# A change to a kernel

A Trainium2 kernel in raw Bass. Each change is traced through the code before it is run; then its result is given, and at the end why.

## The inputs

From the reference program:

~~~python
kernel_name = 'mk_lm_tower_d1_tok_ids512_r4_37d9fa'
~~~

The reference program's inputs, by name, type and shape:

~~~text
x: int32 [8, 1024]
L0_tok_emb_2: float32 [25000, 128]
L0_tok_emb_3: float32 [25000, 128]
L0_tok_emb_4: float32 [25000, 128]
L0_tok_proj_w: float32 [128, 384]
L0_tok_proj_b: float32 [128]
L0_attn_dw: float32 [128, 128, 3]
L0_attn_db: float32 [128]
L0_attn_wq_cr: float32 [128, 128]
L0_attn_bq_cr: float32 [128]
L0_attn_wk_cr: float32 [128, 128]
L0_attn_bk_cr: float32 [128]
L0_attn_wv_cr: float32 [128, 128]
L0_attn_bv_cr: float32 [128]
L0_attn_ln_cr_g: float32 [128]
L0_attn_ln_cr_b: float32 [128]
L0_attn_wq_d: float32 [128, 128]
L0_attn_bq_d: float32 [128]
L0_attn_wk_d: float32 [128, 128]
L0_attn_bk_d: float32 [128]
L0_attn_wv_d: float32 [128, 128]
L0_attn_bv_d: float32 [128]
L0_attn_ln_d_g: float32 [128]
L0_attn_ln_d_b: float32 [128]
L0_attn_wq_c: float32 [128, 128]
L0_attn_bq_c: float32 [128]
L0_attn_wk_c: float32 [128, 128]
L0_attn_bk_c: float32 [128]
L0_attn_wv_c: float32 [128, 128]
L0_attn_bv_c: float32 [128]
L0_attn_ln_c_g: float32 [128]
L0_attn_ln_c_b: float32 [128]
L0_attn_temp: float32 []
L0_attn_gw: float32 [3, 384]
L0_attn_gb: float32 [3]
L0_ffn_W_router: float32 [128, 32]
L0_ffn_b_router: float32 [32]
L0_ffn_W_up: float32 [8, 128, 341]
L0_ffn_b_up: float32 [8, 341]
L0_ffn_W_down: float32 [32, 341, 128]
L0_ffn_b_down: float32 [32, 128]
~~~

## The kernel

This version passes the check below. Parts that the changes do not touch are left out, as marked.

~~~python
from contextlib import ExitStack
import concourse.bass as bass
from concourse import mybir
ALU = mybir.AluOpType
ACT = mybir.ActivationFunctionType
AX_X = mybir.AxisListType.X
F32 = mybir.dt.float32
F32R = mybir.dt.float32r
BF16 = mybir.dt.bfloat16
I32 = mybir.dt.int32
F16 = mybir.dt.float16
B, S, C = 8, 1024, 128
P = 128
NT = S // P
TOK = B * S
TT = TOK // P
VOCAB = 25000
SD = S // 2
XODD = SD + 2
NE, GROUP = 32, 4
NG = NE // GROUP
DFF = 341
FC = 3
FP = (DFF + 1) // FC
TOPK = TOK // NE
HALVES = TOPK // P
LN_EPS = 1e-5
NORM_EPS = 1e-8
SCALE = 1.0 / float(C) ** 0.5
VW = 132
XW = C + NE
BR = 3
UNITS = NT * BR
CHUNKS = P // NE
SPLIT = 1152
EARLY = 5
STEP = 7
BITS = 30
WCOL, _at = {}, 0
for _name, _width in (("conv", 3 * C), ("q_cr", C), ("k_cr", C), ("q_d", C), ("k_d", C), ("qk_c", 2 * C),
                      ("v_cr", VW), ("v_d", VW), ("v_c", VW)):
    WCOL[_name] = (_at, _at + _width)
    _at += _width
WSPLIT = _at
for _name, _width in (("v_nat", 3 * C), ("proj", 3 * C), ("router", NE)):
    WCOL[_name] = (_at, _at + _width)
    _at += _width
WALL = _at
COL = dict(db=0, bq_cr=1, bk_cr=2, bq_d=3, bk_d=4, ln_g=5, ln_b=8, bv=11, gw=14)
NCOL = 23
ROW, _at = {}, 0
for _name, _width in (("proj_b", C), ("bqk_c", 2 * C), ("bv", 3 * C), ("ln_g", 3 * C), ("ln_b", 3 * C),
                      ("b_router", NE), ("gb", 3), ("temp", 1)):
    ROW[_name] = (_at, _at + _width)
    _at += _width
NROW = _at
CON, _at = {}, 0
for _name, _width in (("ident", P), ("same", P), ("upto", P), ("after", P), ("below", P), ("slot", TOPK),
                      ("slotcol", HALVES), ("slotmid", HALVES)):
    CON[_name] = (_at, _at + _width)
    _at += _width
NCON = _at
NEAR = 2 * P
WHO = dict(gram="av", xT="av", qk_raw="v", down="av", q_d="av", k_d="av", q_cr="av", k_cr="av", q_c="av", k_c="av",
           v_cr="v", v_dc="v", x2T="a", route="v", probT="a")
AHEAD_OF_LOOP = """gram0 gram1 gram2 gram3 gram4 gram5 gram6 xT0 k_d0 gram7 q_d0 qk_raw0 gram8 qk_raw1 q_cr0 v_dc0 v_dc1 v_dc2 v_dc3
    xT1 down0 k_d1 k_cr0 qk_raw2 qk_raw3 v_cr0 v_cr1"""
FIRST = ("v_dc4 v_dc5 | v_dc6 v_dc7", "k_c0 k_c1 | q_c0", "gram0+ | q_d1", "| gram1+", "q_cr1 | gram2+", "q_c1 | gram3+",
         "| gram4+", "gram5+ |", "gram6+ |", "| gram7+", "xT0+ | gram8+", "k_d0+ | qk_raw0+", "qk_raw1+ | v_dc0+",
         "| gram0++", "xT1+ |", "k_d1+ | qk_raw2+", "down0+ | qk_raw3+", "k_cr0+ | gram1++", "q_d0+ | v_cr0+",
         "v_cr1+ | v_dc1+", "k_c0+ | gram2++", "k_c1+ | v_dc2+ v_dc3+", "x2T0 q_c0+ | v_dc4+ gram3++",
         "q_cr0+ route0 | v_dc5+ gram4++")
SECOND = ("v_dc6 | v_dc7", "q_d1 | gram5+", "q_cr1 | q_c1", "xT0+ |", "gram6+ | v_dc0+", "k_d0+ | v_dc1+",
          "gram7+ | v_dc2+", "qk_raw0+ | v_dc3+", "| gram8+", "x2T1- | qk_raw1+", "| route1-", "| gram0++", "xT1+ |",
          "k_d1+ | qk_raw2+", "down0+ | qk_raw3+", "k_cr0+ | gram1++", "q_d0+ | v_cr0+", "q_cr0+ | gram2++",
          "k_c0+ | v_cr1+", "k_c1+ | v_dc4+", "q_c0+ | gram3++", "gram4++ | v_dc5+", "x2T0 | v_dc6+", "gram5++ v_dc7+ | route0")
STEADY = ("q_d1 | xT0+", "q_c1 | q_cr1", "k_d0+ | v_dc0+", "gram6+ | v_dc1+", "qk_raw0+ | v_dc2+", "gram7+ | v_dc3+",
          "qk_raw1+ |", "gram8+ |", "|", "x2T1- |", "xT1+ | route1-", "k_d1+ | qk_raw2+", "down0+ | qk_raw3+",
          "k_cr0+ | q_d0+", "q_cr0+ | v_cr0+", "v_cr1+ | gram0++", "k_c0+ | gram1++", "k_c1+ | v_dc4+", "q_c0+ | gram2++",
          "gram3++ | v_dc5+", "gram4++ | v_dc6+", "x2T0 | v_dc7+", "gram5++ | route0", "|")
LAST = tuple(line + extra for line, extra in zip(STEADY, ("",) * 4 + (" probT0", "", " probT1", "", " probT2") + ("",) * 15))
DRAIN = ("|", "|", "|", "probT3- |", "|", "x2T1- |", "route1- |", "|", "x2T2- |", "route2- |")
def named(word, b):
    bare = word.rstrip("+-")
    return bare[:-1], b + word.count("+") - word.count("-"), int(bare[-1])
N = B * UNITS
TAIL = 14
ITEMS = [named(word, 0) for word in AHEAD_OF_LOOP.split()]
PRE = len(ITEMS)
BANK = [k % 4 for k in range(PRE)]
PLACED = {}
for _b in range(B + 1):
    for _i, _line in enumerate(DRAIN if _b == B else LAST if _b == B - 1 else FIRST if _b == 0 else SECOND if _b == 1 else STEADY):
        for _where, _part in enumerate(_line.split("|")):
            _kept = [n for n in (named(word, _b) for word in _part.split()) if 0 <= n[1] < B]
            PLACED[_b * UNITS + _i, _where] = range(len(ITEMS), len(ITEMS) + len(_kept))
            ITEMS += _kept
AT = {item: k for k, item in enumerate(ITEMS)}
SLOT_OF = {ITEMS[k]: s for (s, _), ks in PLACED.items() for k in ks}
A_COUNT, V_COUNT = [0], [0]
for _name, _s, _j in ITEMS:
    A_COUNT.append(A_COUNT[-1] + ("a" in WHO[_name] and (_name, _j) != ("gram", NT)))
    V_COUNT.append(V_COUNT[-1] + ("v" in WHO[_name] and (_name, _j) != ("gram", 0)))
def a_done(*item):
    return A_COUNT[AT[item] + 1]
def v_done(*item):
    return V_COUNT[AT[item] + 1]
def routed(s, j):
    return range(*((0, 4), (4, 7 if s == B - 1 else 8), (7, 8))[j])
def items_at(s):
    return (*PLACED.get((s, 0), ()), *PLACED.get((s, 1), ()))
PARTS = NT * (2 * BR - 1)
def part(i, half=None):
    t, br = i // BR, i % BR
    return t * (2 * BR - 1) + max(2 * br - 1, 0) + ((1 if br else 0) if half is None else half) + 1
UNIT_LONG = 4.9
USED_AT = dict(first=1.5, half0=2.2, half1=2.6, second=4.8)
HELD = dict(item=2.7, half=1.7)
BEFORE, TURNED_ON, _last, _free = {}, {}, {BANK[k]: k for k in range(PRE)}, [0.0, 0.0, 0.0]
for k in range(4, PRE):
    BEFORE[k] = k - 4
for _s in range(N + TAIL):
    _turns = [(_s - 1, half) for half in range(2 if (_s - 1) % BR else 1)] if 0 <= _s - 1 < N else []
    _users = [(k, "first") for k in PLACED.get((_s, 0), ())] + [(_turn, f"half{_turn[1]}") for _turn in _turns]
    for _user, _where in _users + [(k, "second") for k in PLACED.get((_s, 1), ())]:
        _ring = min(range(3), key=lambda j: _free[j])
        _start = max(_s * UNIT_LONG + USED_AT[_where], _free[_ring])
        _free[_ring] = _start + HELD["item" if isinstance(_user, int) else "half"]
        BEFORE[_user] = _last[_ring]
        _last[_ring] = _user
        if isinstance(_user, int):
            BANK.append(_ring)
        else:
            TURNED_ON[_user] = _ring
def build_program(nc, x_tok, emb, weights, cols, rows, consts, cand_bits, w_up, b_up, w_down, out):
    table = nc.dram_tensor("token_table", (TOK, XW), F32, kind="Internal").ap()
    with ExitStack() as ctx:
        def sb(name, shape, dt=F32):
            return ctx.enter_context(nc.sbuf_tensor(name, shape, dt))
        def sem(name):
            return ctx.enter_context(nc.semaphore(name))
        attn = ExitStack()
        def asb(name, shape, dt=F32):
            return attn.enter_context(nc.sbuf_tensor(name, shape, dt))
        scores = ctx.enter_context(nc.psum_tensor("scores", [P, 4 * 512], F32))
        turned = ctx.enter_context(nc.psum_tensor("turned", [P, 2 * 512], F32))
        mixed = ctx.enter_context(nc.psum_tensor("mixed", [P, 2 * 512], F32))
        con = sb("con", [P, NEAR])
# ... lines 149 to 218 left out
        gate_r = asb("gate_r", [P, 2, 3])
# ... lines 220 to 269 left out
        gate_r_ok = sem("gate_r_ok")
        scale_ok = sem("scale_ok")
        u_ok = sem("u_ok")
        z_g = sem("z_g")
        h1_ok = sem("h1_ok")
# ... lines 275 to 292 left out
        def R(name):
            return row[:, ROW[name][0]:ROW[name][1]]
# ... lines 295 to 314 left out
        def _(sp):
# ... lines 316 to 326 left out
            for b in range(B):
                for half in range(2):
                    t = b * NT + half * 4
                    sp.wait_ge(h1_ok, t + 4)
# ... lines 331 to 334 left out
        def _(pe):
# ... lines 336 to 476 left out
            def score(n):
                b, i = divmod(n, UNITS)
                t, br = i // BR, i % BR
                if n >= 2:
                    pe.wait_ge(exped, n - 1)
                if t == 0:
                    pe.wait_ge(item_v, max(v_done(("q_cr", "q_d", "q_c")[br], b, 0),
                                           *(v_done(("k_cr", "k_d", "k_c")[br], b, half) for half in range(1 if br == 0 else 2))))
                if t == NT // 2:
                    pe.wait_ge(item_v, v_done(("q_cr", "q_d", "q_c")[br], b, 1))
                lhs = q_hi[br][:, t * P:(t + 1) * P], q_lo[br][:, t * P:(t + 1) * P]
                for half in range(1 if br == 0 else 2):
                    at = (n % 2) * S + half * 512
                    last = product(scores[:, at:at + 512], lhs, (k_hi[b % 2][br][:, half * 512:(half + 1) * 512],
                                                                 k_lo[b % 2][br][:, half * 512:(half + 1) * 512]))
# ... lines 492 to 500 left out
            def mix(n, half):
                b, i = divmod(n, UNITS)
                t, br = i // BR, i % BR
                pe.wait_ge(pT_ok, b * PARTS + part(i, half))
                if half == 0:
# ... lines 506 to 510 left out
                    if t == 0:
                        pe.wait_ge(item_v, max(v_done("v_cr", b, 1), v_done("v_cr", b, 0)) if br == 0 else
                                   max(v_done("v_dc", b, j) for j in range(NT)))
                last_half = half == (0 if br == 0 else 1)
                for j in range(half * 4, half * 4 + 4):
                    vals = v0[b % 2][:, j, :] if br == 0 else v12[b % 2][:, j, br - 1, :]
# ... lines 517 to 524 left out
            for s in range(N + TAIL):
                if s < N:
# ... lines 527 to 529 left out
                if 0 <= s - 1 < N:
                    turn(s - 1, 0)
                if 0 <= s - 1 < N and (s - 1) % BR:
                    turn(s - 1, 1)
                if 0 <= s - 2 < N:
                    mix(s - 2, 0)
                if 0 <= s - 2 < N and (s - 2) % BR:
# ... lines 537 to 540 left out
        def _(dve):
            def setup():
# ... lines 543 to 547 left out
                for i in range(BR):
                    step(dve.tensor_scalar(gate_w[:, 3 * i:3 * i + 3], col[:, COL["gw"] + 3 * i:COL["gw"] + 3 * i + 3],
                                           col[:, COL["ln_g"] + i:COL["ln_g"] + i + 1], None, ALU.mult))
# ... lines 551 to 560 left out
                step(dve.tensor_scalar(inv_temp[:], R("temp"), 0.01, None, ALU.max))
                for name in ("q_cr", "q_d"):
                    dve.tensor_scalar(W(name), W(name), SCALE, None, ALU.mult)
                    last = dve.tensor_scalar(col[:, COL["b" + name]:COL["b" + name] + 1],
                                             col[:, COL["b" + name]:COL["b" + name] + 1], SCALE, None, ALU.mult)
# ... lines 566 to 570 left out
                for i, name in enumerate(("v_cr", "v_d", "v_c")):
                    dve.tensor_reduce(v_mean[:, i:i + 1], W(name, 0, C), AX_X, ALU.add, negate=True)
                    last = dve.tensor_reduce(v_mean[:, BR + i:BR + i + 1], R("bv")[:, i * C:(i + 1) * C], AX_X, ALU.add,
# ... lines 574 to 576 left out
                step(dve.tensor_scalar(v_mean[:], v_mean[:], 1.0 / C, None, ALU.mult))
                dve.wait_ge(setup_v, 11)
                for i, name in enumerate(("v_cr", "v_d", "v_c")):
                    dve.tensor_scalar(W(name, 0, C), W(name, 0, C), v_mean[:, i:i + 1], None, ALU.add)
                    dve.tensor_scalar(bias_row[:, i * VW:i * VW + C], R("bv")[:, i * C:(i + 1) * C],
# ... lines 582 to 587 left out
                for m in range(2):
                    last = dve.tensor_tensor(logit9[:, m, :, BR:BR + 1], bank(3)[:, 0:3].unsqueeze(2), R("gb").unsqueeze(2), ALU.add)
# ... lines 590 to 594 left out
            def hashes():
# ... lines 596 to 602 left out
                def modulo(v, quot, quot_i):
                    step(dve.tensor_scalar(quot, v, 1.0 / VOCAB, None, ALU.mult))
                    step(dve.tensor_copy(quot_i, quot))
                    step(dve.tensor_copy(quot, quot_i))
                    step(dve.scalar_tensor_tensor(out=v, in0=quot, scalar=-float(VOCAB), in1=v,
                                                  op0=ALU.mult, op1=ALU.add))
                    step(dve.tensor_scalar(quot, v, 0.0, float(VOCAB), ALU.is_lt, ALU.mult))
                    step(dve.tensor_tensor(v, v, quot, ALU.add))
                    step(dve.tensor_scalar(quot, v, float(VOCAB), -float(VOCAB), ALU.is_ge, ALU.mult))
                    step(dve.tensor_tensor(v, v, quot, ALU.add))
                def longer(g, n):
                    step(dve.scalar_tensor_tensor(out=hashed[:, g, 0:n], in0=(hashed[:, g - 1, 0:n] if g else xw[:, 0:n]),
                                                  scalar=64.0, in1=xw[:, g + 1:g + 1 + n], op0=ALU.mult, op1=ALU.add))
# ... lines 616 to 638 left out
            def token(k, s, t):
# ... lines 640 to 642 left out
                if s >= 2:
                    dve.wait_ge(h1_ok, (s - 2) * NT + t + 1)
                at = h[:, (s % 2) * NT + t, :]
                dve.tensor_tensor(at, item_bank(k)[:, 3 * P:4 * P], R("proj_b"), ALU.add).then_inc(item_v, 1)
# ... lines 647 to 652 left out
            def cos_scale(s):
# ... lines 654 to 656 left out
                dve.tensor_scalar(inv_norm[:, 0:2 * NT:2], inv_norm[:, 0:2 * NT:2], inv_temp[:, 0:1], None,
                                  ALU.mult).then_inc(norm_v, 1)
                dve.wait_ge(norm_v, s * 2 + 2)
                for half in range(2):
                    part_qk = qk_raw[:, half * 4:half * 4 + 4, :].rearrange("p t (w c) -> p (t w) c", c=C)
                    dve.tensor_tensor(part_qk, part_qk, inv_norm[:, half * 8:half * 8 + 8].unsqueeze(2).to_broadcast([P, 8, C]),
                                      ALU.mult).then_inc(qk_ready, 1)
            def route_logits(k, s, j):
# ... lines 665 to 668 left out
                dve.tensor_tensor(r_log[:, 0:m, :], item_bank(k)[:, 0:m * NE].rearrange("p (t e) -> p t e", e=NE),
                                  R("b_router").unsqueeze(1).to_broadcast([P, m, NE]), ALU.add).then_inc(item_v, 1)
# ... lines 671 to 675 left out
            def route_probs(s, j):
# ... lines 677 to 683 left out
                dve.tensor_tensor(prob[:, s * NT + t0:s * NT + t0 + m, :], r_exp[:, 0:m, :], inverse, ALU.mult).then_inc(route_v, 1)
                dve.tensor_tensor(trow[:, t0:t0 + m, C:XW], r_exp[:, 0:m, :], inverse, ALU.mult).then_inc(prob_ok, 1)
            def evict(k):
# ... lines 687 to 691 left out
                    low(k, xT_half(xT_lo, j), by_parity(item_bank(k)), xT_half(xT_hi, j))
                elif name == "down":
                    low_bias(k, down_lo[:], item_bank(k), col[:, COL["db"]:COL["db"] + 1], down_hi[:])
                elif name in ("q_cr", "q_d"):
                    br = ("q_cr", "q_d").index(name)
                    low_bias(k, by_parity(q_lo[br][:, at]), from_parity(item_bank(k)), col[:, COL["b" + name]:COL["b" + name] + 1],
                             by_parity(q_hi[br][:, at]))
                elif name in ("k_cr", "k_d"):
                    br = ("k_cr", "k_d").index(name)
                    low_bias(k, k_lo[s % 2][br][:, at], item_bank(k), col[:, COL["b" + name]:COL["b" + name] + 1], k_hi[s % 2][br][:, at])
                elif name == "q_c":
                    low(k, by_parity(q_lo[2][:, at]), from_parity(item_bank(k)), by_parity(q_hi[2][:, at]))
                elif name == "k_c":
                    low(k, k_lo[s % 2][2][:, at], item_bank(k), k_hi[s % 2][2][:, at])
                elif name == "v_cr":
                    add_bias(k, v0[s % 2][:, 2 * j:2 * j + 2, :], item_bank(k)[:, 0:2 * VW].rearrange("p (t c) -> p t c", c=VW),
                             bias_row[:, 0:VW].unsqueeze(1).to_broadcast([P, 2, VW]))
                elif name == "v_dc":
                    add_bias(k, v12[s % 2][:, j, :, :].rearrange("p i c -> p (i c)"), item_bank(k)[:, 0:2 * VW], bias_row[:, VW:3 * VW])
                elif name == "qk_raw":
                    add_bias(k, qk_raw[:, 2 * j:2 * j + 2, :], item_bank(k).rearrange("p (t c) -> p t c", c=2 * C),
                             R("bqk_c").unsqueeze(1).to_broadcast([P, 2, 2 * C]))
                elif name == "route":
                    route_logits(k, s, j)
            def maxima(n):
                width = SD if n % BR == 0 else S
                dve.wait_ge(scored, n + 1)
                dve.tensor_reduce(neg_max[:, n % 4:n % 4 + 1], scores[:, (n % 2) * S:(n % 2) * S + width], AX_X,
                                  ALU.max, negate=True).then_inc(maxed, 1)
            def output(n):
                t, br = n // BR, n % BR
                dve.wait_ge(pv_done, n + 1)
                dve.tensor_copy(o[:, t % 4, br, :], mixed[:, 0:VW]).then_inc(o_ok, 1)
            def tile_stats(n):
                m = n % 2
                dve.wait_ge(o_ok, BR * n + BR)
                for br in range(BR):
                    last = dve.bn_stats(st[:, m, br, :], o[:, n % 4, br, 0:C])
                last.then_inc(o_stats, 1)
                dve.wait_ge(o_stats, n + 1)
                dve.nop(nofuse=True)
                for br in range(BR):
                    last = dve.bn_aggr(mv[:, m, br, :], st[:, m, br, :])
                last.then_inc(o_mv, 1)
            def tile_gate_logits(n):
                m = n % 2
                dve.wait_ge(rstd_ok, n + 1)
                dve.tensor_tensor(logit9[:, m, :, 0:BR], o[:, n % 4, :, C:C + 3].rearrange("p i g -> p g i"),
                                  rstd[:, m, :].unsqueeze(1).to_broadcast([P, 3, BR]), ALU.mult).then_inc(logit_c, 1)
                dve.wait_ge(logit_c, n * 2 + 1)
                dve.tensor_reduce(logit[:, m, :], logit9[:, m, :, :], AX_X, ALU.add).then_inc(logit_c, 1)
                dve.wait_ge(logit_c, n * 2 + 2)
                dve.tensor_reduce(logit_nm[:, m:m + 1], logit[:, m, :], AX_X, ALU.max, negate=True).then_inc(logit_ok, 1)
            def tile_gate(n):
                m = n % 2
                dve.wait_ge(gate_ok, n + 1)
                dve.reciprocal(gate_inv[:, m:m + 1], gate_sum[:, m:m + 1]).then_inc(gate_c, 1)
                dve.wait_ge(gate_c, n + 1)
# ... lines 750 to 763 stand in the diff
                dve.bn_stats(st2[:, m, :], h1[:, n % NT, :]).then_inc(st2_ok, 1)
                dve.wait_ge(st2_ok, n + 1)
                dve.nop(nofuse=True)
                dve.bn_aggr(mv2[:, m, :], st2[:, m, :]).then_inc(mv2_ok, 1)
            hashes()
            setup()
            for k in range(PRE):
                evict(k)
# ... lines 772 to 783 stand in the diff
                    tile_h1_stats((s - 9) // BR)
                if s % BR == 0 and 0 <= s - 6 < N:
# ... lines 786 to 791 stand in the diff
                            route_probs(*ITEMS[k][1:])
                for k in items_at(s + 1):
                    name, seq, j = ITEMS[k]
                    if name == "k_c" and j == 0:
                        cos_scale(seq)
        @block.scalar
        def _(act):
            def high(k, dst, src, bias=0.0):
                act.wait_ge(item_full, k + 1)
                act.activation(dst, src, ACT.Identity, bias=bias).then_inc(item_a, 1)
            def gram_copy(k, t):
                act.wait_ge(item_full, k + 1)
                src, dst = item_bank(k)[:, 0:3 * P].rearrange("p (g t) -> p g t", t=P), gramT_of(t)
                for g0, g1, at in (((0, 2, slice(1, P)), (2, 3, slice(2, P))) if t == 0 else
                                   ((0, 1, slice(0, P)), (1, 3, slice(0, P - 1))) if t == NT - 1 else
                                   ((0, 3, slice(0, P)),)):
                    last = act.activation(dst[:, g0:g1, at], src[:, g0:g1, at], ACT.Identity)
                last.then_inc(item_a, 1)
            def norm_squares(s, i):
                act.wait_ge(item_v, v_done("qk_raw", s, i))
                for t in (2 * i, 2 * i + 1):
                    for which in range(2):
                        last = act.activation(square[:, t, which * C:(which + 1) * C], qk_raw[:, t, which * C:(which + 1) * C],
                                              ACT.Square, accum_out=norm[:, 2 * t + which:2 * t + which + 1])
                    last.then_inc(sq_ready, 1)
            def evict(k):
                name, s, j = ITEMS[k]
                at = slice(j * 512, j * 512 + 512)
                if name == "gram" and j < NT:
                    gram_copy(k, j)
                elif name == "xT":
                    high(k, xT_half(xT_hi, j), by_parity(item_bank(k)))
                elif name == "down":
                    high(k, down_hi[:], item_bank(k), col[:, COL["db"]:COL["db"] + 1])
                elif name in ("q_cr", "q_d"):
                    high(k, by_parity(q_hi[("q_cr", "q_d").index(name)][:, at]), from_parity(item_bank(k)), col[:, COL["b" + name]:COL["b" + name] + 1])
                elif name in ("k_cr", "k_d"):
                    high(k, k_hi[s % 2][("k_cr", "k_d").index(name)][:, at], item_bank(k), col[:, COL["b" + name]:COL["b" + name] + 1])
                elif name == "q_c":
                    high(k, by_parity(q_hi[2][:, at]), from_parity(item_bank(k)))
                elif name == "k_c":
                    high(k, k_hi[s % 2][2][:, at], item_bank(k))
                elif name == "x2T":
                    tiles = routed(s, j)
                    act.wait_ge(item_full, k + 1)
                    act.activation(x2T[:, tiles[0] % 4 * P:(tiles[-1] % 4 + 1) * P], item_bank(k)[:, 0:len(tiles) * P],
                                   ACT.Identity).then_inc(item_a, 1)
                elif name == "probT":
                    m = min(512, (TT // CHUNKS - 1) * P - j * 512)
                    act.wait_ge(item_full, k + 1)
                    act.wait_ge(pv_done, (B - 1) * UNITS)
                    act.activation(probT[:, j * 512:j * 512 + m], item_bank(k)[:, 0:m], ACT.Identity).then_inc(item_a, 1)
            def route_exp(s, j):
                m = len(routed(s, j))
                act.wait_ge(route_v, (s * 2 + j) * 5 + 2)
                act.activation(r_exp[:, 0:m, :], r_sub[:, 0:m, :], ACT.Exp).then_inc(route_e, 1)
            def tile_gate_exp(n):
                m = n % 2
                act.wait_ge(logit_ok, n + 1)
                act.activation(gate_e[:, m, :], logit[:, m, :], ACT.Exp, bias=logit_nm[:, m:m + 1],
                               accum_out=gate_sum[:, m:m + 1]).then_inc(gate_ok, 1)
            def exponent(n):
                t, br = n // BR, n % BR
                b, i = divmod(n, UNITS)
                width = SD if br == 0 else S
                act.wait_ge(maxed, n + 1)
                if n >= 2:
                    act.wait_ge(turn_done, (n - 2) // UNITS * PARTS + part((n - 2) % UNITS))
                act.activation(probs[:, n % 2, 0:width], scores[:, (n % 2) * S:(n % 2) * S + width], ACT.Exp,
                               bias=neg_max[:, n % 4:n % 4 + 1],
                               accum_out=exp_sum[:, t % 4, br:br + 1]).then_inc(exped, 1)
            def keep_turned(n, half):
                b, i = divmod(n, UNITS)
                if n >= 2 and half == 0:
                    act.wait_ge(pv_done, n - 1)
                act.wait_ge(turn_done, b * PARTS + part(i, half))
                act.activation(pT[:, n % 2, half * 512:half * 512 + 512], shared_bank(TURNED_ON[n, half]), ACT.Identity).then_inc(pT_ok, 1)
            def normalise(s, half):
                act.wait_ge(ln1_rstd, s * 2 + half + 1)
                for t in range(half * 4, half * 4 + 4):
                    act.activation(xn[:, t, :], h[:, (s % 2) * NT + t, :], ACT.Identity, bias=shift1[:, t:t + 1],
                                   scale=rstd1[:, t:t + 1]).then_inc(x_ready, 1)
            def tile_x2(n):
                m, t, b = n % 2, n % NT, n // NT
                if t % 4 == 0 and b > 0:
                    act.wait_ge(row_stored[t // 4], b * 16)
                act.wait_ge(rstd2_ok, n + 1)
                act.activation(trow[:, t, 0:C], h1[:, t, :], ACT.Identity, bias=shift2[:, m:m + 1],
                               scale=rstd2[:, m:m + 1]).then_inc(x2_ok, 1)
            act.wait_ge(loaded, 64)
            act.wait_ge(weights_ready, 1)
            for k in range(PRE):
                evict(k)
                if ITEMS[k] == ("gram", 0, 6):
                    normalise(0, 0)
                if ITEMS[k] == ("q_cr", 0, 0):
                    normalise(0, 1)
                if ITEMS[k][0] == "qk_raw":
                    norm_squares(0, ITEMS[k][2])
            for s in range(N + TAIL):
                for k in PLACED.get((s - 1, 1), ()):
                    evict(k)
                if s % BR == 1 and 0 <= s - 7 < N:
                    tile_gate_exp((s - 7) // BR)
                for where in range(2):
                    for k in PLACED.get((s - 1 - where, where), ()):
                        if ITEMS[k][0] == "route":
                            route_exp(*ITEMS[k][1:])
                if s % BR == 2 and 0 <= s - 11 < N:
                    tile_x2((s - 11) // BR)
                for k in PLACED.get((s, 0), ()):
                    evict(k)
                if 0 <= s - 1 < N:
                    keep_turned(s - 1, 0)
                if s < N:
                    exponent(s)
                if 0 <= s - 1 < N and (s - 1) % BR:
                    keep_turned(s - 1, 1)
                for k in (*PLACED.get((s - 1, 1), ()), *PLACED.get((s, 0), ())):
                    if ITEMS[k][0] == "qk_raw":
                        norm_squares(*ITEMS[k][1:])
                for k in items_at(s + 2):
                    if ITEMS[k][0] == "xT":
                        normalise(*ITEMS[k][1:])
        @block.gpsimd
        def _(pool):
            def gathers(s, t):
                if t >= 4:
                    pool.wait_ge(item_full, AT["gram", s, t - 4] + 1)
                elif s > 0:
                    pool.wait_ge(item_full, AT["gram", s - 1, t + 4] + 1)
                for g in range(3):
                    pool.indirect_dma_start(gram[:, t % 4, g, :], None, emb[g],
                                            bass.IndirectOffsetOnAxis(ap=ids[:, s, t, g:g + 1], axis=0)
                                            ).then_inc(gathered[t % 4], 16)
            def token_rstd(s, half):
                part = rstd1[:, half * 4:half * 4 + 4]
                pool.wait_ge(ln1_mv, s * NT + half * 4 + 4)
                pool.nop(nofuse=True)
                move = shift1[:, half * 4:half * 4 + 4]
                pool.tensor_scalar(move, mv1[:, half * 4:half * 4 + 4, 0], -1.0, None, ALU.mult)
                pool.tensor_scalar(part, mv1[:, half * 4:half * 4 + 4, 1], LN_EPS, None, ALU.add).then_inc(ln1_g, 1)
                pool.wait_ge(ln1_g, s * 4 + half * 2 + 1)
                pool.tensor_tensor(part, part, m_half[:, 0:4], ALU.pow).then_inc(ln1_g, 1)
                pool.wait_ge(ln1_g, s * 4 + half * 2 + 2)
                pool.tensor_tensor(move, move, part, ALU.mult).then_inc(ln1_rstd, 1)
            def cos_norm(s):
                pool.wait_ge(sq_ready, s * NT + NT)
                pool.tensor_tensor(norm[:], norm[:], p_half[:], ALU.pow).then_inc(norm_g, 1)
                pool.wait_ge(norm_g, s * 2 + 1)
                pool.nop(nofuse=True)
                pool.tensor_scalar(norm[:], norm[:], NORM_EPS, None, ALU.add).then_inc(norm_g, 1)
            def tile_rstd(n):
                m = n % 2
                pool.wait_ge(exped, BR * n + BR)
                s = exp_sum[:, n % 4, :]
                pool.tensor_tensor(sum_sq[:, m, :], s, s, ALU.mult).then_inc(rstd_g, 1)
                pool.wait_ge(rstd_g, n * 3 + 1)
                pool.nop(nofuse=True)
                pool.tensor_scalar(var_eps[:, m, :], sum_sq[:, m, :], LN_EPS, None, ALU.mult).then_inc(rstd_g, 1)
                pool.wait_ge(rstd_g, n * 3 + 2)
                pool.wait_ge(o_mv, n + 1)
                pool.tensor_tensor(var_eps[:, m, :], var_eps[:, m, :], mv[:, m, :, 1], ALU.add).then_inc(rstd_g, 1)
                pool.wait_ge(rstd_g, n * 3 + 3)
                pool.tensor_tensor(rstd[:, m, :], var_eps[:, m, :], m_half[:, 0:BR], ALU.pow).then_inc(rstd_ok, 1)
            def tile_sum(n):
                m, t, b = n % 2, n % NT, n // NT
                pool.wait_ge(scale_ok, n + 1)
                pool.tensor_tensor(zb[:, m, :, :], R("ln_b").rearrange("p (i c) -> p i c", c=C),
                                   gate[:, m, :].unsqueeze(2).to_broadcast([P, BR, C]), ALU.mult).then_inc(z_g, 1)
# ... lines 962 to 968 stand in the diff
                pool.wait_ge(z_g, n * 4 + 4)
                if t % 4 == 0 and b > 0:
                    pool.wait_ge(h1_stored[t // 4], b * 16)
                pool.tensor_tensor(h1[:, t, :], u[:, m, 0, :], u[:, m, 2, :], ALU.add).then_inc(h1_ok, 1)
            def tile_rstd2(n):
                m = n % 2
                pool.wait_ge(mv2_ok, n + 1)
                if n >= 2:
                    pool.wait_ge(x2_ok, n - 1)
                pool.tensor_scalar(shift2[:, m:m + 1], mv2[:, m, 0:1], -1.0, None, ALU.mult)
                pool.tensor_scalar(ve2[:, m:m + 1], mv2[:, m, 1:2], LN_EPS, None, ALU.add).then_inc(ve2_ok, 1)
                pool.wait_ge(ve2_ok, n + 1)
                pool.tensor_tensor(rstd2[:, m:m + 1], ve2[:, m:m + 1], m_half[:, 0:1], ALU.pow).then_inc(pow2_ok, 1)
                pool.wait_ge(pow2_ok, n + 1)
                pool.tensor_tensor(shift2[:, m:m + 1], shift2[:, m:m + 1], rstd2[:, m:m + 1], ALU.mult).then_inc(rstd2_ok, 1)
            pool.memset(xwi[:], 0).then_inc(setup_g, 1)
            pool.memset(wide[:], 0.0).then_inc(setup_g, 1)
            pool.memset(mean_w[:], 1.0 / C).then_inc(setup_g, 1)
            pool.memset(m_half[:], -0.5).then_inc(setup_g, 1)
            pool.memset(p_half[:], 0.5).then_inc(setup_g, 1)
            pool.memset(xT_hi[:, SD:XODD].bitcast(F32), 0.0)
            pool.memset(xT_lo[:, SD:XODD].bitcast(F32), 0.0).then_inc(setup_g, 1)
            pool.memset(gramT[:, 0, :, 0:1], 0.0)
            pool.memset(gramT[:, 0, 2, 1:2], 0.0)
            pool.memset(gramT[:, 3, 1:3, P - 1:P], 0.0).then_inc(setup_g, 1)
            pool.wait_ge(setup_g, 7)
            pool.wait_ge(ids_ready, 2)
            for t in range(NT):
                gathers(0, t)
                if t == 6:
                    token_rstd(0, 0)
            token_rstd(0, 1)
            cos_norm(0)
            for s in (2, 3):
                for k in items_at(s):
# ... lines 1004 to 1013 stand in the diff
                    name, seq, j = ITEMS[k]
                    if name == "xT":
                        token_rstd(seq, j)
                    if name == "k_c" and j == 0:
                        cos_norm(seq)
                for k in items_at(s + 4):
                    name, seq, j = ITEMS[k]
                    if name == "gram" and j < NT:
                        gathers(seq, j)
        first_part.__exit__(None, None, None)
        attn.close()
        experts(nc, ctx, consts, con, prob, probT, (bits_i, bits_x, bits_in), (*h1_stored, *row_stored), scores, turned, mixed, table,
                w_up, b_up, w_down, out)
def experts(nc, ctx, consts, con, prob, probT, bits, stored, scores, turned, mixed, table, w_up, b_up, w_down, out):
    CT = TT // CHUNKS
    RW = P + 2
    GE = 8
    GROUPS = NE // GE
    OUT_OF_REACH = 2.0 * TOK
    def sb(name, shape, dt=F32):
        return ctx.enter_context(nc.sbuf_tensor(name, shape, dt))
    def sem(name):
        return ctx.enter_context(nc.semaphore(name))
    far = sb("far", [P, NCON - NEAR])
    far_in = sem("far_in")
    def K(name):
        lo, hi = CON[name]
        return con[:, lo:hi] if hi <= NEAR else far[:, lo - NEAR:hi - NEAR]
    ident = K("ident")
    less_one = sb("less_one", [P, P], F16)
    less_two = sb("less_two", [P, P], F16)
    fours = sb("fours", [NE + 1, P], F16)
    limits = sb("limits", [NE + 1, 2], F16)
    bits_i, bits_x, bits_in = bits
    odd = sb("odd", [P, CT * P - SPLIT])
    below = sb("below", [P, CT * P], BF16)
    below_a = sb("below_a", [P, CT * P - SPLIT], BF16)
    count = sb("count", [P, 1], F16)
    count_a = sb("count_a", [P, 1], F16)
    cand = sb("cand", [P, 1], I32)
    if_kept = sb("if_kept", [P, 1], I32)
    if_dropped = sb("if_dropped", [P, 1], I32)
    thr = sb("thr", [P, NE])
    ones_bf = sb("ones_bf", [P, P], BF16)
    upto_bf = sb("upto_bf", [P, P], BF16)
    after_bf = sb("after_bf", [P, P], BF16)
    below_bf = sb("below_bf", [P, P], BF16)
    slot_bf = sb("slot_bf", [P, TOPK], BF16)
    over = sb("over", [P, TT, NE], BF16)
    tie = sb("tie", [P, TT, NE], BF16)
    reach_bf = sb("reach_bf", [P, TT, NE], BF16)
    far_down = sb("far_down", [P, P], BF16)
    earlier = sb("earlier", [TT, TT, GE], BF16)
    tile_sums = sb("tile_sums", [TT, GROUPS, 2, GE], BF16)
    ties_before = sb("ties_before", [TT, GROUPS, TT, GE], BF16)
    chosen = sb("chosen", [P, TT + 1, NE], BF16)
    ranks = sb("ranks", [TT, NE, RW], BF16)
    before = sb("before", [TT, NE])
    reached = sb("reached", [TT, NE, TOPK], BF16)
    less = sb("less", [P, NE * HALVES, P], BF16)
# ... lines 1074 to 1300 left out
    def _(dve):
# ... lines 1302 to 1346 left out
        def count_before(g):
            dve.wait_ge(made, 6)
            dve.wait_ge(sums_a, g + 1)
            dve.tensor_tensor(ties_before[:, g, :, :], earlier[:],
                              tile_sums[:, g, 1, :].unsqueeze(1).to_broadcast([TT, TT, GE]), ALU.mult).then_inc(ties_ok, 1)
        def choose(g):
# ... lines 1353 to 1357 left out
            dve.scalar_tensor_tensor(out=chosen[:, 1:TT + 1, at], in0=place_bank(g).rearrange("p (t e) -> p t e", e=GE),
                                     scalar=float(TOPK), in1=reach_bf[:, :, at], op0=ALU.is_le, op1=ALU.mult
# ... lines 1360 to 1375 left out
        def find_rows(g):
# ... lines 1377 to 1388 left out
            dve.tensor_scalar(second, second, 0.5, P / 2.0, ALU.mult, ALU.add)
            at = slice(e0 * HALVES, e1 * HALVES)
            dve.tensor_scalar(slot_f[:, at], tile_no[:, at], float(P), -float(P), ALU.mult, ALU.add).then_inc(slots_v, 1)
# ... lines 1392 to 1406 left out
        def weigh(e):
# ... lines 1408 to 1410 left out
            for half in range(HALVES):
                last = dve.tensor_scalar(yw[:, e % EB, half, :],
                                         down_bank[:, half * C:(half + 1) * C],
                                         xg[:, e % XB, half, C + e:C + e + 1], None, ALU.mult)
# ... lines 1415 to 1535 left out
def kernel(**inputs):
# ... lines 1537 to 1545 left out
    for br in ("cr", "d", "c"):
        parts += [a(f"wv_{br}").T, zero3]
    parts += [a(f"wv_{br}") for br in ("cr", "d", "c")]
# ... lines 1549 to 1582 left out
~~~

## The check

Each version is built for the chip and then run in the instruction-level simulator with its race detector on. The run must end, and the outputs must be finite and agree with the reference within bounds. A version can fail by a data race, a semaphore race, a deadlock, NaN or inf, wrong values, a read of memory that it has not written, or a refusal by the build. The simulator fills memory that was never written with NaN and refuses most reads of bytes that still belong to an earlier tile. The race detector takes semaphore waits and drains, with what follows from them, as order. Queue order serves between TensorE's matmuls and transposes, except in the row-tile case below; on another engine it does not order a compute instruction's write after an earlier compute instruction's read, whatever the distance. It also counts as data races, when nothing orders them, two engines on one PSUM bank and 32-partition quadrant, reads included; two matmuls from different row tiles of one tiling mode into one bank and quadrant; and two Pool instructions in which different Q7 cores both read or both write the same 16 partitions, the cores being counted from each operand's start partition. A wait on an engine's compute instruction covers its earlier compute instructions. Most reads of SBUF or PSUM bytes last written under another tensor's name are refused, padding included.

## Change 1, to the kernel above

~~~diff
--- before.py
+++ after.py
@@ -750,14 +750,15 @@
                 dve.scalar_tensor_tensor(out=gate_r[:, m, :], in0=gate_e[:, m, :], scalar=gate_inv[:, m:m + 1],
                                          in1=rstd[:, m, :], op0=ALU.mult, op1=ALU.mult).then_inc(gate_r_ok, 1)
                 dve.tensor_scalar(gate[:, m, :], gate_e[:, m, :], gate_inv[:, m:m + 1], None, ALU.mult).then_inc(scale_ok, 1)
-                dve.wait_ge(gate_r_ok, n + 1)
-                if n >= 2:
-                    dve.wait_ge(h1_ok, n - 1)
-                for br in range(BR):
-                    last = dve.scalar_tensor_tensor(out=u[:, m, br, :], in0=o[:, n % 4, br, 0:C],
-                                                    scalar=gate_r[:, m, br:br + 1], in1=R("ln_g")[:, br * C:(br + 1) * C],
-                                                    op0=ALU.mult, op1=ALU.mult)
-                last.then_inc(u_ok, 1)
+            def tile_gain(n, br):
+                m = n % 2
+                if br == 0:
+                    dve.wait_ge(gate_r_ok, n + 1)
+                    if n >= 2:
+                        dve.wait_ge(h1_ok, n - 1)
+                dve.scalar_tensor_tensor(out=u[:, m, br, :], in0=o[:, n % 4, br, 0:C],
+                                         scalar=gate_r[:, m, br:br + 1], in1=R("ln_g")[:, br * C:(br + 1) * C],
+                                         op0=ALU.mult, op1=ALU.mult).then_inc(u_ok, 1)
             def tile_h1_stats(n):
                 m = n % 2
                 dve.wait_ge(h1_ok, n + 1)
@@ -772,12 +773,12 @@
             for s in range(N + TAIL):
                 if 0 <= s - 3 < N:
                     output(s - 3)
-                if s % BR == 2 and 0 <= s - 5 < N:
-                    tile_stats((s - 5) // BR)
                 for k in PLACED.get((s - 1, 1), ()):
                     evict(k)
                 if s < N:
                     maxima(s)
+                if s % BR == 2 and 0 <= s - 5 < N:
+                    tile_stats((s - 5) // BR)
                 for k in PLACED.get((s, 0), ()):
                     evict(k)
                 if s % BR == 0 and 0 <= s - 9 < N:
@@ -786,6 +787,10 @@
                     tile_gate_logits((s - 6) // BR)
                 if s % BR == 1 and 0 <= s - 7 < N:
                     tile_gate((s - 7) // BR)
+                    tile_gain((s - 7) // BR, 0)
+                    tile_gain((s - 7) // BR, 1)
+                if s % BR == 2 and 0 <= s - 8 < N:
+                    tile_gain((s - 8) // BR, 2)
                 for where in range(2):
                     for k in PLACED.get((s - 1 - where, where), ()):
                         if ITEMS[k][0] == "route":
@@ -962,7 +967,7 @@
                 pool.wait_ge(z_g, n * 4 + 1)
                 pool.tensor_tensor(zb[:, m, 0, :], zb[:, m, 0, :], h[:, (b % 2) * NT + t, :], ALU.add).then_inc(z_g, 1)
                 pool.wait_ge(z_g, n * 4 + 2)
-                pool.wait_ge(u_ok, n + 1)
+                pool.wait_ge(u_ok, n * BR + BR)
                 pool.tensor_tensor(u[:, m, :, :], u[:, m, :, :], zb[:, m, :, :], ALU.add).then_inc(z_g, 1)
                 pool.wait_ge(z_g, n * 4 + 3)
                 pool.tensor_tensor(u[:, m, 0, :], u[:, m, 0, :], u[:, m, 1, :], ALU.add).then_inc(z_g, 1)
@@ -1004,10 +1009,10 @@
                     if ITEMS[k][0] == "gram":
                         gathers(*ITEMS[k][1:])
             for s in range(N + TAIL):
+                if s % BR == 2 and 0 <= s - 5 < N:
+                    tile_rstd((s - 5) // BR)
                 if s % BR == 2 and 0 <= s - 8 < N:
                     tile_sum((s - 8) // BR)
-                if s % BR == 2 and 0 <= s - 5 < N:
-                    tile_rstd((s - 5) // BR)
                 if s % BR == 1 and 0 <= s - 10 < N:
                     tile_rstd2((s - 10) // BR)
                 for k in items_at(s + 2):
~~~

### Trace

1. The diff, hunk by hunk.
- Hunk 1 (DVE) cuts the three `u` writes out of `tile_gate` into `tile_gain(n, br)`. The waits on `gate_r_ok` and `h1_ok` stay under `br == 0`, and each write now increments `u_ok`. Buffers: `u[:, m, br]`, `o[:, n % 4, br]`, `gate_r[:, m]`.
- Hunk 2 (DVE) moves `tile_stats` from after `output` to after `maxima(s)`. It touches `st`, `mv`, `o_stats`, `o_mv`.
- Hunk 3 (DVE) calls gains 0 and 1 at s = 3n+7 and gain 2 at s = 3n+8.
- Hunk 4 (Pool) changes the wait from `u_ok >= n + 1` to `n * BR + BR`.
- Hunk 5 (Pool) puts `tile_rstd` before `tile_sum` when s % 3 == 2.

2. Does the count of `u_ok` match? Tile 0 gives 1, 2 at s = 7 and 3 at s = 8, and Pool waits for 3. Tile 30 brings it from 90 to 93, wait 93. Tile 63 ends at 192, wait 63*3+3 = 192. All increments come from one engine in tile order: gain (n,2) at 3n+8 precedes gain (n+1,0) at 3n+10. Reaching 3n+3 therefore needs all three writes of tile n. The last gain is at s = 197, and the loop runs to 205. No other printed line uses `u_ok`.

3. Is each `u` write ordered after the old readers? The buffer has two slots. Gain (n,0) waits `h1_ok >= n-1`, which is the completion of tile n-2's final `h1` add; that add comes behind Pool's `z_g` waits for the earlier adds. Gains 1 and 2 issue on DVE after that wait, so they inherit it. For n = 0 and 1 the slots are fresh. Pool's in-place add on `u` starts only after `u_ok` covers all three parts, so gain 2 cannot collide with it.

4. Is `gate_r` visible to gain 2, one slot later? It is written by `tile_gate(n)` with `gate_r_ok`, and gain 0 waits `gate_r_ok >= n + 1`; gain 2 comes later in the same stream. The Trainium skill's vector page warns that the DVE drain is not enough for a same-engine read after write; here a semaphore wait stands between. The `o` reads were ordered by `dve.wait_ge(o_ok, BR * n + BR)` in `tile_stats(n)`, at s = 3n+5.

5. Write after read on DVE: queue order does not count, so two overwrites matter.
- `gate_r[:, m]` is rewritten by `tile_gate(n+2)` at s = 3n+13. Gain 2's read is at 3n+8. `tile_h1_stats(n)` at 3n+9 waits `h1_ok >= n + 1`, which follows Pool's wait on `u_ok` 3n+3. Ordered.
- `o[:, n % 4]` is rewritten from `output(3n+12)` at s = 3n+15, after the same wait. Ordered.

6. `tile_stats` later in the slot. At s = 3n+5 its waits used to stand ahead of `evict` and `maxima(s)`. What do those write? `maxima` writes `neg_max[n % 4]`, whose old reader is ACT; `scored` follows PE's `wait_ge(exped, n - 1)`, which covers unit n-2, hence n-4. The visible evictions write `xT_lo`, `down_lo`, `k_lo`, `q_lo`, `v0`, `v12`, `qk_raw`. The helpers `low` and `add_bias`, part of `token` and `route_logits` are left out, and nothing is claimed on their waits. For `st[:, m]`, the old read is `bn_aggr(n-2)`; Pool waited `o_mv` for it, then gave `rstd_ok`, which DVE waited in `tile_gate_logits(n-2)` at s = 3n. The same chain covers Pool's read of `mv`. These do not depend on where in slot 3n+5 the statistics stand.

7. Pool swap: does `tile_rstd(n)` at s = 3n+5 now overwrite `rstd[:, m]` before DVE has read tile n-2's? Earlier `tile_sum(n-1)` stood in front, with `scale_ok >= n`. Now the last Pool wait of that kind is in `tile_sum(n-2)` at s = 3n+2: `scale_ok >= n-1`, which is tile n-2's `gate` write. The `gate_r` instruction reading `rstd[:, m]` stands just before it, and the logits reading it stand before that; a wait covers earlier instructions. Example n = 2, s = 11: tile_sum(0) at s = 8 waited `scale_ok >= 1`. Exactly one tile of slack was needed and it is there.
The same wait follows DVE's `rstd_ok` wait for n-2, so Pool's own old reads of `sum_sq` and `var_eps` in that slot are finished as well. n = 0 and 1 have no earlier user.

8. Neighbours of the swap. `tile_sum(n-1)` writes `zb[:, m]`, last read by tile n-3's `u` add, behind `z_g` (n-3)*4+3, already waited. It shares nothing with `tile_rstd(n)`. All operands are full-height from partition 0, so each Q7 core keeps its partitions.

9. Deadlock over the swap? Pool at 3n+5 waits `o_mv >= n+1` before it can give `h1` of tile n-1. DVE must reach `tile_stats(n)` without needing that. `tile_h1_stats(n-1)` is at 3n+6, later. Gain (n-1,0) at 3n+4 needs only tile n-3. `maxima(3n+5)` needs `score`, which needs `exped` of two units back. Gain (n-1,2) comes at 3n+5 after `tile_stats(n)`, with no Pool wait of its own. First trip, s = 5: `tile_rstd(0)` alone. Last: `tile_rstd(63)` at 194, then `tile_sum(62)`.

10. `token` waits `h1_ok >= (s-2)*NT + t + 1`. Tile t of block b needs DVE slot 24b+3t+8, taking `gram j` as token j-1.
STEADY: gram4++ (t=3) is evicted at 20, needs 17; gram5++ (t=4) at 22, needs 20; gram6 (t=5) at 27, needs 23; gram7 at 29, needs 26; gram8 at 31, needs 29. SECOND: gram5+ at 26 against 20, gram8+ at 33 against 29, gram4++ at 21 against 17, gram5++ at 23 against 20. FIRST: gram4++ at 24 against 17. The smallest margin is two slots.

11. Other paths back into Pool. An `xT` item at s needs `token_rstd` at Pool slot s-2, which now may stand behind gain 2 at DVE slot s-2. Of PE's slot s-2, DVE at s-2 needs only `scored` and the bank of (s-2,0); ACT's `normalise` wait sits at the end of its slot s-2, after its own evictions and exponent. `cos_scale` stands at the end of DVE slot s, after the gain, and needs Pool slot s-1. `tile_gate_logits(n)` at 3n+6 needs only `tile_rstd(n)`, which is now earlier. No cycle closes.

12. Operands: `tile_gain` uses the same `scalar_tensor_tensor`, pointer scalar and shapes as before. Arithmetic is unchanged, so values stay.

13. Weighing: no fault found on the printed lines. The riskiest new access is Pool's earlier overwrite of `rstd[:, m]`, closed by `pool.wait_ge(scale_ok, n + 1)` in the previous slot's `tile_sum`. The remaining doubt is in left-out helpers that might have leaned on the waits of `tile_stats`. A pass is forecast.

Verdict before the run: it passes the check (chance of passing: 88 in 100).

### Result

The version passed the check. It also gave the right result on a Trainium2 chip.

## Why change 1 passed

A near version deadlocked:

~~~text
DeadlockException: Deadlock detected!
simulate(): machine quiescent with 11 timeline(s) still parked — deadlock:
  Core 0: DVE waits for PL, PL waits for DVE.
  The program has branches, so an instruction said to be still to come may never run.
  Core 0: DVE is stuck at I-8815 (TensorTensor, kernel.py:646): h1_ok (Sem146) is 20 and must be >= 21. PL I-14822 (TensorTensor, kernel.py:975) would add 1, but comes 3 instructions after I-14817, where PL is stuck; 43 more instructions would add to it.
[cut]
~~~

From that version to this one (the hunks that bear on the fault; one other is left out):

~~~diff
--- before.py
+++ after.py
@@ -69,21 +69,21 @@
          "| gram4+", "gram5+ |", "gram6+ |", "| gram7+", "xT0+ | gram8+", "k_d0+ | qk_raw0+", "qk_raw1+ | v_dc0+",
          "| gram0++", "xT1+ |", "k_d1+ | qk_raw2+", "down0+ | qk_raw3+", "k_cr0+ | gram1++", "q_d0+ | v_cr0+",
-         "v_cr1+ | v_dc1+", "k_c0+ | gram2++", "k_c1+ | v_dc2+ v_dc3+", "q_c0+ | v_dc4+ gram3++",
-         "x2T0 q_cr0+ | v_dc5+ gram4++ route0")
+         "v_cr1+ | v_dc1+", "k_c0+ | gram2++", "k_c1+ | v_dc2+ v_dc3+", "x2T0 q_c0+ | v_dc4+ gram3++",
+         "q_cr0+ route0 | v_dc5+ gram4++")
 SECOND = ("v_dc6 | v_dc7", "q_d1 | gram5+", "q_cr1 | q_c1", "xT0+ |", "gram6+ | v_dc0+", "k_d0+ | v_dc1+",
-          "gram7+ | v_dc2+", "qk_raw0+ | v_dc3+", "| gram8+", "| qk_raw1+", "x2T1- |", "| gram0++ route1-", "xT1+ |",
+          "gram7+ | v_dc2+", "qk_raw0+ | v_dc3+", "| gram8+", "x2T1- | qk_raw1+", "| route1-", "| gram0++", "xT1+ |",
           "k_d1+ | qk_raw2+", "down0+ | qk_raw3+", "k_cr0+ | gram1++", "q_d0+ | v_cr0+", "q_cr0+ | gram2++",
-          "k_c0+ | v_cr1+", "k_c1+ | v_dc4+", "q_c0+ | gram3++", "gram4++ | v_dc5+", "gram5++ | v_dc6+", "x2T0 v_dc7+ | route0")
+          "k_c0+ | v_cr1+", "k_c1+ | v_dc4+", "q_c0+ | gram3++", "gram4++ | v_dc5+", "x2T0 | v_dc6+", "gram5++ v_dc7+ | route0")
 STEADY = ("q_d1 | xT0+", "q_c1 | q_cr1", "k_d0+ | v_dc0+", "gram6+ | v_dc1+", "qk_raw0+ | v_dc2+", "gram7+ | v_dc3+",
-          "qk_raw1+ |", "gram8+ |", "|", "|", "xT1+ | x2T1-", "k_d1+ route1- | qk_raw2+", "down0+ | qk_raw3+",
+          "qk_raw1+ |", "gram8+ |", "|", "x2T1- |", "xT1+ | route1-", "k_d1+ | qk_raw2+", "down0+ | qk_raw3+",
           "k_cr0+ | q_d0+", "q_cr0+ | v_cr0+", "v_cr1+ | gram0++", "k_c0+ | gram1++", "k_c1+ | v_dc4+", "q_c0+ | gram2++",
-          "gram3++ | v_dc5+", "gram4++ | v_dc6+", "gram5++ | v_dc7+", "x2T0 |", "route0 |")
+          "gram3++ | v_dc5+", "gram4++ | v_dc6+", "x2T0 | v_dc7+", "gram5++ | route0", "|")
 LAST = tuple(line + extra for line, extra in zip(STEADY, ("",) * 4 + (" probT0", "", " probT1", "", " probT2") + ("",) * 15))
-DRAIN = ("|", "|", "|", "probT3- |", "|", "|", "x2T1- |", "route1- |", "|", "x2T2- |", "route2- |")
+DRAIN = ("|", "|", "|", "probT3- |", "|", "x2T1- |", "route1- |", "|", "x2T2- |", "route2- |")
 def named(word, b):
     bare = word.rstrip("+-")
     return bare[:-1], b + word.count("+") - word.count("-"), int(bare[-1])
 N = B * UNITS
-TAIL = 15
+TAIL = 14
 ITEMS = [named(word, 0) for word in AHEAD_OF_LOOP.split()]
 PRE = len(ITEMS)
@@ -782,12 +782,14 @@
                 for k in PLACED.get((s, 0), ()):
                     evict(k)
-                if s % BR == 1 and 0 <= s - 10 < N:
-                    tile_h1_stats((s - 10) // BR)
+                if s % BR == 0 and 0 <= s - 9 < N:
+                    tile_h1_stats((s - 9) // BR)
                 if s % BR == 0 and 0 <= s - 6 < N:
                     tile_gate_logits((s - 6) // BR)
                 if s % BR == 1 and 0 <= s - 7 < N:
                     tile_gate((s - 7) // BR)
-                if 0 <= (s - 7) // BR < N // BR:
-                    tile_gain((s - 7) // BR, (s - 7) % BR)
+                    tile_gain((s - 7) // BR, 0)
+                    tile_gain((s - 7) // BR, 1)
+                if s % BR == 2 and 0 <= s - 8 < N:
+                    tile_gain((s - 8) // BR, 2)
                 for where in range(2):
                     for k in PLACED.get((s - 1 - where, where), ()):
@@ -1008,10 +1010,10 @@
                         gathers(*ITEMS[k][1:])
             for s in range(N + TAIL):
-                if s % BR == 0 and 0 <= s - 9 < N:
-                    tile_sum((s - 9) // BR)
                 if s % BR == 2 and 0 <= s - 5 < N:
                     tile_rstd((s - 5) // BR)
-                if s % BR == 2 and 0 <= s - 11 < N:
-                    tile_rstd2((s - 11) // BR)
+                if s % BR == 2 and 0 <= s - 8 < N:
+                    tile_sum((s - 8) // BR)
+                if s % BR == 1 and 0 <= s - 10 < N:
+                    tile_rstd2((s - 10) // BR)
                 for k in items_at(s + 2):
                     name, seq, j = ITEMS[k]
~~~

A tight place is the loop between `token` and the late third gain. `token` makes DVE wait for `h1_ok >= (s - 2) * NT + t + 1`. Pool gives that tile's `h1` only after `pool.wait_ge(u_ok, n * BR + BR)`, so DVE must issue the tile's gain 2 before it evicts the token. This rule comes from the code's in-order streams, and the message confirms it.

The near version broke it. It asked for `h1_ok >= 21` and had 20: sequence 4, t = 4, tile 20. Its `STEADY` held "gram5++ | v_dc7+" at index 21, so DVE evicted the token at slot 2*24 + 21 = 69. `tile_gain((s - 7) // BR, (s - 7) % BR)` put gain (20, 2) at slot 69 too, but after that slot's evictions. Pool's `tile_sum(20)` was likely parked on `u_ok` at 63; the message does not name the semaphore.

Here `if s % BR == 2 and 0 <= s - 8 < N:` issues gain (20, 2) at slot 68, and "gram5++ | route0" at index 22 evicts the token at slot 70. Pool's moved `tile_rstd` needs `tile_stats(21)`, also DVE slot 68, so it closes no cycle either.

The chip run also gave the right result.

The trace in hindsight. The forecast was right. Step 10 decided it, with step 9: it computed the slot 24b+3t+8 for gain 2 and compared the late tokens (all but gram6+ and gram7+ of `SECOND`, at 28 against 23 and 30 against 26), with "gram5++ (t=4) at 22, needs 20", which is the pair that deadlocked in the near version. One phrase is false. Step 13 says "in the previous slot's `tile_sum`"; the closing wait is in `tile_sum(n-2)` at slot 3n+2, three slots before `tile_rstd(n)` at 3n+5, as step 7 had it. Step 6 and step 13 left open waits in left-out helpers such as `low` and `add_bias`; the pass settles for the simulator's checks that none leaned on the earlier place of `tile_stats`.

To carry over. When a producer's last piece is moved to a later slot of an unrolled in-order schedule, compare its new slot, and its place inside that slot, with each instruction on the same engine that waits, through another engine, for the result.
